# A change to a kernel

A Trainium2 kernel in raw Bass. Each change is traced through the code before it is run; then its result is given, and at the end why.

## The inputs

From the reference program:

~~~python
kernel_name = 'mk_gnn_resnorm_d4_gnn_r32_a80f78'
~~~

The reference program's inputs, by name, type and shape:

~~~text
x: float32 [3125, 128]
src: int32 [100000]
dst: int32 [100000]
edge_attr_64: float32 [100000, 64]
edge_weight: float32 [100000]
node_type_100: int32 [3125]
L0_gnn_Ws: float32 [5, 128, 128]
L0_gnn_bs: float32 [5, 128]
L1_gnn_W1: float32 [128, 128]
L1_gnn_as1: float32 [4, 32]
L1_gnn_ad1: float32 [4, 32]
L1_gnn_b1: float32 [128]
L1_gnn_W2: float32 [128, 128]
L1_gnn_as2: float32 [4, 32]
L1_gnn_ad2: float32 [4, 32]
L1_gnn_b2: float32 [128]
L1_gnn_W3: float32 [128, 128]
L1_gnn_as3: float32 [1, 128]
L1_gnn_ad3: float32 [1, 128]
L1_gnn_b3: float32 [128]
L2_gnn_emb: float32 [100, 128]
L2_gnn_Wd: float32 [64, 128]
L2_gnn_bd: float32 [128]
L2_gnn_Wc: float32 [256, 128]
L2_gnn_bc: float32 [128]
L3_gnn_W1: float32 [128, 128]
L3_gnn_b1: float32 [128]
L3_gnn_W2: float32 [128, 128]
L3_gnn_b2: float32 [128]
~~~

## The kernel

This version passes the check below. Parts that the changes do not touch are left out, as marked.

~~~python
from contextlib import ExitStack
import numpy as np
import concourse.bass as bass
from concourse import mybir
P = 128
N, E, D = 3125, 100000, 128
NB = -(-N // P)
NP_ = NB * P
T = 784
EP = P * T
SLOTS = 4
CT = 14
CT0 = 7
# ... lines 14 to 16 left out
GB = 3
NG = -(-NB // GB)
NL0 = 5
# ... lines 20 to 25 left out
CSCALE = 2.0 ** 40
GSZ, SSZ = 1904, 1904
PASSES = [dict(kind="first", H=0, RW=2 * D, W=D, CT=CT0)]
PASSES += [dict(kind="max", H=0, RW=D, W=D, CT=CT) for _ in range(NL0 - 1)]
PASSES += [dict(kind="gat", H=h, RW=D + 2 * h, W=D + 2 * h, CT=CT) for h in (4, 4)]
NPASS = len(PASSES)
for k, ps in enumerate(PASSES):
# ... lines 33 to 35 left out
    ps["chunk_base"] = SLOTS * ps["slot_base"]
CF = 8
# ... lines 38 to 43 stand in the diff
    ALU, ACT, AX = mybir.AluOpType, mybir.ActivationFunctionType, mybir.AxisListType
    ctx = ExitStack()
    with ctx:
        def sb(name, shape, dt=fp32):
            return ctx.enter_context(nc.sbuf_tensor(name, shape, dt))
        def sem(name):
            return ctx.enter_context(nc.semaphore(name))
        def dram(name, shape):
            return nc.dram_tensor(name, shape, fp32, kind="Internal").ap()
        table = {w: dram(f"table{w}", (NP_, w)) for w in (2 * D, D, D + 8)}
        runs = {w: dram(f"runs{w}", (EP, w)) for w in (D, D + 8)}
        adj = dram("adj", (NP_, NP_))
        runs_cf = dram("runs_cf", (EP, D))
        starts_ad = {h: dram(f"starts_ad{h}", (EP, h)) for h in (4,)}
        src_i = sb("src_i", [P, T + SLOTS * CT], i32)
# ... lines 59 to 62 left out
        idx = [sb(f"idx{b}", [P, CT], i32) for b in range(SLOTS)]
# ... lines 64 to 66 left out
        S = [S_all[:, b * SSZ:(b + 1) * SSZ] for b in range(SLOTS)]
        X = sb("X", [P, NB, D])
        XRES = sb("XRES", [P, NB, D])
        R = sb("R", [P, NB * (D + 8)])
        Hx = sb("Hx", [P, NB * (D + 8)])
        dst_i = Hx[:, 0:T].bitcast(i32)
        xT = sb("xT", [P, NP_])
        aggT = sb("aggT", [P, NP_])
        AGG = S_all[:, 0:NB * D].rearrange("p (b d) -> p b d", d=D)
        ad_e = sb("ad_e", [P, 4, NP_ // 4])
        ident = sb("ident", [P, P])
# ... lines 78 to 80 left out
        bias = sb("bias", [P, NDENSE, D])
# ... lines 82 to 92 left out
        ea_all = aux[:, 2 * CT0 * P:]
# ... lines 94 to 112 left out
        nodes = sb("nodes", [P, 16, NB])
        nodes_i = sb("nodes_i", [P, 3, NB], i32)
# ... lines 115 to 131 left out
        ec = sb("ec", [P, CT, 4])
        mbuf = sb("mbuf", [P, CT + 1, 4])
        mp = sb("mp", [P, CT, 4])
# ... lines 135 to 140 stand in the diff
        PS = ctx.enter_context(nc.psum_tensor("PS", [P, 8, 512], fp32))
        (N_CNT, N_END, N_START, N_DEG, N_HAS, N_DINV, N_P, N_T0, N_T1, N_FREE, N_HI, N_BLK) = range(12)
        (N_POS, N_MAX, N_ROW1, N_ROW2, N_NEG, N_SELF, N_INV, N_E1) = (N_CNT, N_END, N_START, N_P, N_T0, N_T1, N_FREE, N_HI)
# ... lines 144 to 147 left out
        chain_v = sem("chain_v")
# ... lines 149 to 172 left out
        x_ready = sem("x_ready")
        xT_ps = sem("xT_ps")
        xT_sb = sem("xT_sb")
        h_ps = sem("h_ps")
        h_sb = sem("h_sb")
        agg_ready = sem("agg_ready")
        aggT_ps = sem("aggT_ps")
        aggT_sb = sem("aggT_sb")
        table_stored = sem("table_stored")
        ad_scattered = sem("ad_scattered")
        ad_first = sem("ad_first")
        ad_loaded = sem("ad_loaded")
        idx_staged = [sem(f"idx_staged{b}") for b in range(SLOTS)]
# ... lines 186 to 201 left out
        fix_in = sem("fix_in")
        fix_arg = sem("fix_arg")
# ... lines 204 to 210 stand in the diff
        ln_std = sem("ln_std")
        item_idx = sem("item_idx")
# ... lines 213 to 244 left out
        acc_T = sem("acc_T")
        acc_used = sem("acc_used")
# ... lines 247 to 249 left out
        gcn_T = sem("gcn_T")
        gcn_out = sem("gcn_out")
        out_ready = sem("out_ready")
        out_stored = sem("out_stored")
        def rows(buf, w):
            return buf[:, 0:NB * w].rearrange("p (b w) -> p b w", w=w)
        def node_rows(ap):
# ... lines 257 to 262 stand in the diff
            return G[b][:, 0:ps["CT"] * ps["RW"]].rearrange("p (t w) -> p t w", w=ps["RW"])
        def s_rows(b, ps):
            return S[b][:, 0:ps["CT"] * ps["W"]].rearrange("p (t w) -> p t w", w=ps["W"])
        def s_cf(b):
            return S[b][:, CT0 * D:2 * CT0 * D].rearrange("p (t w) -> p t w", w=D)
        def ps_rows(bank, g, w):
            return PS[:, bank, 0:w * len(blocks(g))].rearrange("p (b w) -> p b w", w=w)
# ... lines 270 to 281 left out
            slot = adj_slot(q)[0]
            return (G_all, S_all)[slot // 2][:, (slot % 2) * NP_:(slot % 2 + 1) * NP_]
# ... lines 284 to 291 stand in the diff
        def _(sp):
            nonlocal N_SETUP
            def load(dst, src):
                nonlocal N_SETUP
                N_SETUP += 1
                sp.dma_start(dst, src).then_inc(setup_in, 16)
# ... lines 298 to 321 left out
            def load_ea(c, b):
                sp.dma_start(ea[b][:, :], ea_view[:, bass.ds(c * CT0 * NRBF, CT0 * NRBF)]).then_inc(ea_in[b], 16)
            for b in range(SLOTS):
                load_ea(b, b)
            sp.wait_ge(zero_ready, 1)
            for h in (4,):
                sp.dma_start(starts_ad[h].rearrange("(p t) h -> p (t h)", t=T), ad_e[:, :, :].rearrange("p h t -> p (h t)")[:, 0:T * h]).then_inc(zero_stored, 16)
            sp.wait_ge(emb_rows, 16 * NB)
            sp.dma_start(node_rows(table[2 * D])[:, :, D:2 * D], AGG[:, :, :]).then_inc(emb_stored, 16)
# ... lines 331 to 338 stand in the diff
                    sp.dma_start(R[:, 0:T * H], starts_ad[H].rearrange("(p t) h -> p (t h)", t=T)).then_inc(ad_loaded, 16)
                run_view = runs[w].rearrange("(p t) w -> p (t w)", t=T)
                cf_view = runs_cf.rearrange("(p t) w -> p (t w)", t=T)
                def store_block(item):
                    blk = sp.value_load(item_blk[0:1, bass.ds(item, 1)], min_val=0, max_val=NB - 1)
                    ends = sp.value_load(item_last[0:1, bass.ds(item, 1)], min_val=0, max_val=1)
                    sp.wait_ge(item_added, NBANK * item + NBANK)
                    sp.dma_start(adj.rearrange("(b p) d -> p b d", p=P)[:, :, bass.ds(blk * P, P)],
                                 counts.rearrange("p (b d) -> p b d", d=P), cond=ends).then_inc(item_stored, 16)
                def store(i, last=False):
                    for b in range(SLOTS):
# ... lines 350 to 352 left out
                        sp.wait_ge(chunk_done[b], base + i + 1)
                        sp.dma_start(run_view[:, bass.ds(c * ct * w, ct * w)], S[b][:, 0:ct * w]).then_inc(run_stored[b], 16)
                        if ps["kind"] == "first":
                            sp.dma_start(cf_view[:, bass.ds(c * ct * w, ct * w)], S[b][:, ct * w:2 * ct * w]).then_inc(run_stored[b], 16)
                        if ps["kind"] == "first":
                            if not last:
                                sp.wait_ge(ea_ps, c + 1)
                                load_ea(c + SLOTS, b)
                if k == 1:
                    sp.wait_ge(item_tab, 1)
                store(0)
# ... lines 364 to 369 stand in the diff
                    pass
                elif q < NB + 2:
                    sp.wait_ge(adj_used, q - 1)
                elif q < 2 * NB:
                    sp.wait_ge(pair_w, q - NB - 1)
                elif q < 2 * NB + SLOTS:
                    sp.wait_ge(pair_w, NB)
# ... lines 377 to 387 stand in the diff
            def link(ins):
                nonlocal count
                count += 1
                ins.then_inc(chain_g, 1)
                gp.wait_ge(chain_g, count)
# ... lines 393 to 400 left out
            C = D // 4
# ... lines 402 to 413 left out
            def gather(dst, src, ix, s):
                gp.indirect_dma_start(out=dst, out_offset=None, in_=src,
                                      in_offset=bass.IndirectOffsetOnAxis(ap=ix, axis=0)).then_inc(s, 16)
            gp.wait_ge(setup_in, 16 * N_SETUP)
            for b in range(NB):
                gather(AGG[:, b, :], A["L2_gnn_emb"], ztype[:, b:b + 1], emb_rows)
            gp.wait_ge(p_ready, 1)
            for b in range(NB):
                if b >= SLOTS:
                    gp.wait_ge(ends_used, b - SLOTS + 1)
                gather(G[b % SLOTS][:, 0:T].bitcast(i32), A["dst"].rearrange("(p t) -> p t", t=T),
                       nodes_i[:, 2, b:b + 1], ends_rows[b % SLOTS])
            gp.wait_ge(ends_used, NB)
# ... lines 427 to 444 stand in the diff
                        gr = g_rows(b, ps)
                        if not (first and k == 0):
                            gp.wait_ge(chunk_done[b], base + i)
                        gp.wait_ge(idx_staged[b], base + i + 1)
                        gp.sem_inc(go, 1)
# ... lines 450 to 455 left out
                n0 = k + (1 if k else 0)
                for b in range(SLOTS):
                    stored = 16 * (base + ps["ITER"] + PASSES[0]["ITER"])
                    gp.wait_ge(run_stored[b], stored)
                for r, fx in seams:
                    gather(fx[:, 0:w], r, edge_i[:, 0:1], fix_in)
                gp.wait_ge(fix_new, k + 1)
                for r, fx in seams:
                    gp.indirect_dma_start(out=r, out_offset=bass.IndirectOffsetOnAxis(ap=edge_i[:, 1:2], axis=0),
                                          in_=fx[:, 0:w], in_offset=None,
                                          bounds_check=EP - 1, oob_is_err=False).then_inc(fix_out, 16)
# ... lines 467 to 476 stand in the diff
                        for half, m in ((0, P), (1, NSLOT - P)):
                            gather(rows_a[2 * q + half][0:m, :].bitcast(i32), edges, edge_i[0:m, 3 + half:4 + half], item_rows)
                    nc.gpsimd.iota(iota_n, pattern=[[1, NP_]], base=0, channel_multiplier=0).then_inc(iota_ready, 1)
            gp.wait_ge(min_ready, 1)
            nc.gpsimd.memset(den_sum, 0.0).then_inc(den_clear, 1)
            gp.wait_ge(den_clear, 1)
            for m in range(NB):
                gp.wait_ge(pair_w, m + 1)
                if m:
                    gp.wait_ge(pair_den, m)
                nc.gpsimd.tensor_tensor(den_sum, den_sum, soft_w[m % 2], ALU.add).then_inc(pair_den, 1)
        @block.scalar
        def _(act):
# ... lines 490 to 493 left out
            def weight(dst, src):
# ... lines 495 to 497 left out
                nc.scalar.copy(dst, src).then_inc(w_sb, 1)
            for l in range(NL0):
                weight(WR[:, l, 0:D], PS[:, 4, 0:D])
            for j, h in enumerate((4, 4, 1)):
                weight(wT[:, :], PS[:, 4, 0:D])
# ... lines 503 to 528 stand in the diff
                        if kind == "first":
# ... lines 530 to 532 left out
                            for hf, m in ((0, 4), (1, 3)):
                                ins = nc.scalar.copy(eaT[0:NRBF, b % 2, hf * 512:hf * 512 + m * P], PS[0:NRBF, hf, 0:m * P])
                            ins.then_inc(ea_sb, 1)
                        if kind == "gat":
# ... lines 537 to 545 stand in the diff
                        chunk_work(i)
                i = ps["ITER"] - 1
                for b in range(SLOTS):
# ... lines 549 to 555 left out
                    if kind == "gat":
# ... lines 557 to 562 stand in the diff
                    nc.scalar.activation(EE[0:H, :, :], DD[0:H, :, :], ACT.Exp).then_inc(tail_exp, 1)
# ... lines 564 to 581 stand in the diff
            act.wait_ge(rows_sb, 2)
            hx = rows(Hx, WIDTH[GAT3])
            for m in range(NB):
# ... lines 585 to 589 left out
                nc.scalar.activation(soft_w[m % 2], dst_row[1], ACT.Exp, bias=nodes[:, N_NEG, m:m + 1]).then_inc(pair_exp, 1)
            act.wait_ge(pair_mm, NB)
            act.wait_ge(pair_max, NB)
# ... lines 593 to 607 stand in the diff
            pe.wait_ge(part_ready, 1)
            nc.tensor.matmul(PS[:, 5, 0:P], small[:, 1:2].to_broadcast([P, P]), ident[:, :], start=True, stop=True)
            nc.tensor.matmul(PS[:, 5, P:P + 1], shift[:, :], small[:, 1:2], start=True, stop=True).then_inc(part_rows, 1)
            pe.wait_ge(flag_ready, 1)
            nc.tensor.matmul(PS[:, 5, 2 * P:3 * P], small[:, 8:9].to_broadcast([P, P]), ident[:, :], start=True, stop=True).then_inc(flag_rows, 1)
# ... lines 613 to 627 left out
            nc.tensor.matmul(PS[:, 6, 0:NB], wrap[:, :], nd(N_T1), start=False, stop=True).then_inc(start_ps, 1)
# ... lines 629 to 637 stand in the diff
                        ins = nc.tensor.transpose(PS[:, g % 2, n * P:(n + 1) * P], src[:, b, :], ident[:, :])
                    ins.then_inc(xT_ps, 1)
# ... lines 640 to 642 left out
            def product(d, g):
                w = WIDTH[d]
                pe.wait_ge(xT_sb, NG * d + g + 1)
                if NG * d + g >= 2:
                    pe.wait_ge(h_sb, NG * d + g - 1)
# ... lines 648 to 652 left out
                ins.then_inc(h_ps, 1)
            for k, ps in enumerate(PASSES):
# ... lines 655 to 660 stand in the diff
                        for t in range(GE):
# ... lines 662 to 666 left out
                if kind_max(ps):
# ... lines 668 to 688 left out
                    if k > 1:
                        pe.wait_ge(h_sb, NG * (k + 1))
# ... lines 691 to 693 left out
                if kind == "first":
                    pe.wait_ge(h_sb, NG)
                    def filters(i, first=False):
                        for b in range(SLOTS):
# ... lines 698 to 701 left out
                            pe.sem_inc(go, 1)
# ... lines 703 to 734 left out
                if H:
                    nc.tensor.transpose(PS[:, 6, P:P + H], dV[0:H, 0:P], ident[0:H, 0:H])
                    ins = nc.tensor.transpose(PS[:, 6, 2 * P:2 * P + H], mV[0:H, 0:P], ident[0:H, 0:H])
# ... lines 738 to 752 stand in the diff
            pe.wait_ge(min_one, 1)
# ... lines 754 to 770 left out
            hx = rows(Hx, WIDTH[GAT3])
# ... lines 772 to 783 left out
            for g in range(NG):
                if g >= 2:
                    pe.wait_ge(acc_used, g - 1)
# ... lines 787 to 792 stand in the diff
                dense(d)
                pe.wait_ge(h_sb, NG * (d + 1))
# ... lines 795 to 803 left out
                pe.sem_inc(gcn_ps, 1)
                pe.wait_ge(gcn_sb, r + 1)
                for g in range(NG):
                    if g >= 2:
                        pe.wait_ge(gcn_out, r * NG + g - 1)
                    for n, b in enumerate(blocks(g)):
                        ins = nc.tensor.transpose(PS[:, g % 2, n * P:(n + 1) * P], xT[:, b * P:(b + 1) * P], ident[:, :])
                    ins.then_inc(gcn_T, 1)
                pe.wait_ge(gcn_out, (r + 1) * NG)
        @block.vector
        def _(dve):
            vec = nc.vector
            count = 0
            def link(ins):
                nonlocal count
                count += 1
                ins.then_inc(chain_v, 1)
                dve.wait_ge(chain_v, count)
            def tt(o, a, b, op):
                return vec.tensor_tensor(o, a, b, op)
            def ts(o, a, s1, s2, op0, op1=None):
                return vec.tensor_scalar(o, a, s1, s2, op0, op1) if op1 is not None else vec.tensor_scalar(o, a, s1, None, op0)
            link(vec.memset(ad_e[:, :, :], 0.0))
            vec.memset(src_i[:, T:T + SLOTS * CT], 0).then_inc(zero_ready, 1)
# ... lines 828 to 968 left out
            dve.wait_ge(hi_ps, 1)
# ... lines 970 to 1013 stand in the diff
                if H:
# ... lines 1015 to 1026 left out
                def one_hot(item, t):
                    ts(dst_hot[:, t, :], iota_n[:, 0:P], item_dst[:, t, bass.ds(item, 1)], CSCALE, ALU.is_equal, ALU.mult)
                    ts(src_hot[t], iota_n, item_src[:, t, bass.ds(item, 1)], None, ALU.is_equal).then_inc(hot_ready, 1)
                def add_bank(item, j):
                    n = min(512, NP_ - 512 * j)
                    own = counts[:, 512 * j:512 * j + n]
                    vec.scalar_tensor_tensor(own, own, item_keep[:, bass.ds(item, 1)], PS[:, j, 0:n], ALU.mult, ALU.add).then_inc(item_added, 1)
                def chunk(i, b, first):
# ... lines 1035 to 1048 left out
                    dve.wait_ge(gathered[b], ps["gath_base"] + 16 * ct * (i + 1))
# ... lines 1050 to 1098 left out
                    else:
# ... lines 1100 to 1118 left out
                        C = D // H
# ... lines 1120 to 1139 left out
                with dve.Fori(1, it) as i:
                    for b in range(SLOTS):
                        chunk(i, b, False)
                        if kind == "first":
                            dve.wait_ge(chunk_done[b], i + 1)
                            dve.sem_inc(filt_used, 1)
# ... lines 1146 to 1153 left out
                else:
# ... lines 1155 to 1158 left out
                    tt(DD[0:H, 1, :], prevm[0:H, :], mV[0:H, 1:P + 1], ALU.subtract).then_inc(tail_arg, 1)
# ... lines 1160 to 1172 left out
                else:
# ... lines 1174 to 1176 left out
                    tt(fxm[:, 1, 0:H], cm, fxm[:, 2, 0:H], ALU.subtract).then_inc(fix_arg, 1)
                    dve.wait_ge(fix_exp, k - 4)
                    hv = lambda a: a.rearrange("p (h c) -> p h c", h=H)
                    bc = lambda a: a.unsqueeze(2).to_broadcast([P, H, D // H])
                    link(tt(hv(FX[:, 0:D]), hv(FX[:, 0:D]), bc(fxe[:, 0, 0:H]), ALU.mult))
                    link(tt(hv(FX2[:, 0:D]), hv(PS[:, 6, 0:P]), bc(fxe[:, 1, 0:H]), ALU.mult))
                    link(tt(FX[:, 0:D], FX[:, 0:D], FX2[:, 0:D], ALU.add))
                    link(tt(FX[:, D:D + H], FX[:, D:D + H], fxe[:, 0, 0:H], ALU.mult))
# ... lines 1185 to 1233 stand in the diff
            vec.tensor_reduce(small[:, 20:21], a_s, AX.X, ALU.min).then_inc(min_ready, 1)
            dve.wait_ge(min_T, 1)
            vec.tensor_reduce(small[0:1, 21:22], PS[0:1, 7, 0:P], AX.X, ALU.min).then_inc(min_one, 1)
# ... lines 1237 to 1240 left out
            for m in range(NB):
                adj_wait(dve, m)
                vec.scalar_tensor_tensor(big_max, adj_tile(m), nodes[:, N_POS, m:m + 1], big_max, ALU.min, ALU.max).then_inc(adj_used, 1)
                dve.wait_ge(adj_used, m + 1)
            dve.sem_inc(max_ready, 1)
            for g in range(NG):
                bs = slice(blocks(g)[0], blocks(g)[-1] + 1)
                dve.wait_ge(max_T, g + 1)
                vec.tensor_reduce(nodes[:, N_MAX, bs], ps_rows(g % 2, g, D), AX.X, ALU.max).then_inc(max_used, 1)
# ... lines 1250 to 1256 left out
            vec.scalar_tensor_tensor(nd(N_ROW2), a_d, 0.2, nd(N_MAX), ALU.mult, ALU.subtract).then_inc(rows_ready, 1)
            link(tt(nd(N_E1), a_s, a_d, ALU.add))
            link(vec.scalar_tensor_tensor(nd(N_E1), nd(N_E1), 0.2, nd(N_E1), ALU.mult, ALU.max))
            tt(nd(N_SELF), nd(N_E1), nd(N_MAX), ALU.subtract).then_inc(self_arg, 1)
# ... lines 1261 to 1269 left out
            link(vec.scalar_tensor_tensor(nd(N_INV), PS[:, 7, 0:NB], 1.0 / CSCALE, nd(N_SELF), ALU.mult, ALU.add))
            link(ts(nd(N_INV), nd(N_INV), 1e-16, None, ALU.add))
# ... lines 1272 to 1309 stand in the diff
    def padded(a, n, fill=0):
# ... lines 1311 to 1325 left out
~~~

## The check

Each version is built for the chip and then run in the instruction-level simulator with its race detector on. The run must end, and the outputs must be finite and agree with the reference within bounds. A version can fail by a data race, a semaphore race, a deadlock, NaN or inf, wrong values, a read of memory that it has not written, or a refusal by the build. The simulator fills memory that was never written with NaN and refuses most reads of bytes that still belong to an earlier tile.

## Change 1, to the kernel above

~~~diff
--- before.py
+++ after.py
@@ -38,6 +38,7 @@
 NDENSE = 11
 DENSE_OF_PASS = [0, 1, 2, 3, 4, 5, 6]
 GAT3 = 7
+POST = [range(0, 4), range(4, 7), range(7, NG)]
 WIDTH = [D] * 5 + [D + 8, D + 8, D + 2] + [D] * 3
 def program(nc, A, out):
     fp32, i32, i16, bf16 = mybir.dt.float32, mybir.dt.int32, mybir.dt.int16, mybir.dt.bfloat16
@@ -135,6 +136,7 @@
         dc = sb("dc", [P, 2, CT, 4])
         pc = sb("pc", [P, 2, CT, 4])
         tmpr = sb("tmpr", [P, D])
+        tmpg = ea_all[:, 8 * NB * 4:8 * NB * 4 + GB * D].rearrange("p (b d) -> p b d", d=D)
         stats = ea_all[:, NP_ // 2:NP_ // 2 + 6 * NB].rearrange("p (b s) -> p b s", s=6)
         mv = sb("mv", [P, NB, 2])
         na = ea_all[:, 0:8 * NB * 4].rearrange("p (q n) -> p q n", q=8)
@@ -204,7 +206,9 @@
         fix_exp = sem("fix_exp")
         fix_new = sem("fix_new")
         fix_out = sem("fix_out")
-        end_in = sem("end_in")
+        end_in = [sem(f"end_in{g}") for g in range(NG)]
+        cf_in = sem("cf_in")
+        cf_ready = sem("cf_ready")
         post_arg = sem("post_arg")
         post_exp = sem("post_exp")
         ln_var = sem("ln_var")
@@ -257,6 +261,8 @@
             return ap.rearrange("(b p) w -> p b w", p=P)
         def blocks(g):
             return range(GB * g, min(NB, GB * g + GB))
+        def span(g):
+            return slice(blocks(g)[0], blocks(g)[-1] + 1)
         def src_of(d):
             return XRES if d in (0, 5, 8, 9) else X
         def g_rows(b, ps):
@@ -284,8 +290,6 @@
         def adj_wait(eng, q):
             slot, n = adj_slot(q)
             eng.wait_ge(adj_in[slot], 16 * n)
-        def end_gathers(k):
-            return 16 * NB * (k + 2)
         block = ctx.enter_context(nc.Block())
         N_SETUP = 0
         @block.sync
@@ -331,8 +335,9 @@
             for k, ps in enumerate(PASSES):
                 ct, w, H, base = ps["CT"], ps["W"], ps["H"], ps["slot_base"]
                 d = DENSE_OF_PASS[k]
-                sp.wait_ge(h_sb, NG * (d + 1))
-                sp.dma_start(node_rows(table[ps["RW"]])[:, :, 0:WIDTH[d]], rows(Hx, WIDTH[d])).then_inc(table_stored, 16)
+                for g in range(NG):
+                    sp.wait_ge(h_sb, NG * d + g + 1)
+                    sp.dma_start(node_rows(table[ps["RW"]])[:, span(g), 0:WIDTH[d]], rows(Hx, WIDTH[d])[:, span(g), :]).then_inc(table_stored, 16)
                 if H:
                     j = k - 5
                     sp.wait_ge(ad_scattered, 16 * NB * (j + 1))
@@ -364,6 +369,7 @@
                 with sp.Fori(1, ps["ITER"] - 1) as i:
                     store(i)
                 store(ps["ITER"] - 1, last=True)
+            n_out = 0
             sp.wait_ge(h_sb, NG * (GAT3 + 1))
             for q in range(4 * NB):
                 if q < 2:
@@ -377,11 +383,17 @@
                 else:
                     sp.wait_ge(adj_used, q - NB - SLOTS + 1)
                 sp.dma_start(adj_tile(q), adj[(q % NB) * P:(q % NB + 1) * P, :]).then_inc(adj_in[adj_slot(q)[0]], 16)
-            sp.wait_ge(out_ready, 1)
-            full = N // P
-            sp.dma_start(out[0:full * P, :].rearrange("(b p) d -> p b d", p=P), X[:, 0:full, :]).then_inc(out_stored, 16)
-            sp.dma_start(out[full * P:N, :], X[0:N - full * P, full, :]).then_inc(out_stored, 16)
-            sp.wait_ge(out_stored, 32)
+            for g in range(NG):
+                sp.wait_ge(out_ready, g + 1)
+                a, n = blocks(g)[0] * P, min(N - blocks(g)[0] * P, len(blocks(g)) * P)
+                full = n // P
+                if full:
+                    sp.dma_start(out[a:a + full * P, :].rearrange("(b p) d -> p b d", p=P), X[:, blocks(g)[0]:blocks(g)[0] + full, :]).then_inc(out_stored, 16)
+                    n_out += 1
+                if n % P:
+                    sp.dma_start(out[a + full * P:a + n, :], X[0:n % P, blocks(g)[0] + full, :]).then_inc(out_stored, 16)
+                    n_out += 1
+            sp.wait_ge(out_stored, 16 * n_out)
         @block.gpsimd
         def _(gp):
             count = 0
@@ -427,18 +439,19 @@
             gp.wait_ge(nodes_ready, 1)
             for k, ps in enumerate(PASSES):
                 ct, w, H, base, rw = ps["CT"], ps["W"], ps["H"], ps["slot_base"], ps["RW"]
-                gp.wait_ge(table_stored, 16 * (k + 1))
                 if k == 0:
                     gp.wait_ge(emb_stored, 16)
                 if H:
-                    j = k - 5
-                    gp.wait_ge(h_sb, NG * (DENSE_OF_PASS[k] + 1))
                     gp.wait_ge(zero_stored, 16)
                     hv = rows(Hx, rw)
                     for b in range(NB):
+                        if b % GB == 0:
+                            gp.wait_ge(h_sb, NG * DENSE_OF_PASS[k] + b // GB + 1)
                         gp.indirect_dma_start(out=starts_ad[H], out_offset=bass.IndirectOffsetOnAxis(ap=nodes_i[:, 1, b:b + 1], axis=0),
                                               in_=hv[:, b, D + H:D + 2 * H], in_offset=None,
                                               bounds_check=EP - 1, oob_is_err=False).then_inc(ad_scattered, 16)
+                gp.wait_ge(table_stored, 16 * NG * (k + 1))
+                if H:
                     gather(ad0[:, 0:rw], table[rw], edge_i[:, 2:3], ad_first)
                 def gathers(i, first=False):
                     for b in range(SLOTS):
@@ -467,10 +480,10 @@
                 gp.wait_ge(fix_out, 16 * (n0 + len(seams)))
                 rv = rows(R, w)
                 for b in range(NB):
-                    gather(rv[:, b, :], runs[w], nodes_i[:, 0, b:b + 1], end_in)
+                    gather(rv[:, b, :], runs[w], nodes_i[:, 0, b:b + 1], end_in[b // GB])
                 if k == 0:
                     for b in range(NB):
-                        gather(AGG[:, b, :], runs_cf, nodes_i[:, 0, b:b + 1], end_in)
+                        gather(AGG[:, b, :], runs_cf, nodes_i[:, 0, b:b + 1], cf_in)
                     gp.wait_ge(item_idx, 1)
                     for q, name in enumerate(("src", "dst")):
                         edges = A[name].rearrange("(g e) -> g e", e=GE * P)
@@ -503,26 +516,35 @@
                 weight(WR[:, 5 + j, D:D + 2 * h], PS[:, 4, 0:2 * h])
             act.wait_ge(deg_ready, 1)
             nc.scalar.activation(nd(N_T0), nd(N_T0), ACT.Sqrt).then_inc(dinv_root, 1)
-            def transposed(d, dst, ps_sem, sb_sem, n0):
-                for g in range(NG):
-                    m = P * len(blocks(g))
-                    act.wait_ge(ps_sem, n0 + g + 1)
-                    if g == 0 and d >= 1 and sb_sem is xT_sb:
-                        act.wait_ge(h_ps, NG * d)
-                    nc.scalar.copy(dst[:, GB * P * g:GB * P * g + m], PS[:, g % 2, 0:m]).then_inc(sb_sem, 1)
-            n_tail = n_fix = n_soft = n_post = n_ln = 0
-            def norm_root():
+            def transposed(dst, ps_sem, sb_sem, g, n0):
+                m = P * len(blocks(g))
+                act.wait_ge(ps_sem, n0 + g + 1)
+                if g == 0 and sb_sem is xT_sb and n0:
+                    act.wait_ge(h_ps, n0)
+                nc.scalar.copy(dst[:, GB * P * g:GB * P * g + m], PS[:, g % 2, 0:m]).then_inc(sb_sem, 1)
+            n_tail = n_fix = n_ln = 0
+            def norms(d=None):
                 nonlocal n_ln
-                n_ln += 1
-                act.wait_ge(ln_var, n_ln)
-                nc.scalar.activation(mv[:, :, 1], mv[:, :, 1], ACT.Sqrt).then_inc(ln_std, 1)
+                for g in range(NG + 1):
+                    if g < NG:
+                        act.wait_ge(ln_var, n_ln + g + 1)
+                        nc.scalar.activation(mv[:, span(g), 1], mv[:, span(g), 1], ACT.Sqrt).then_inc(ln_std, 1)
+                    if g and d is not None:
+                        transposed(xT, xT_ps, xT_sb, g - 1, NG * d)
+                n_ln += NG
+            def layer_function(f, k, g):
+                act.wait_ge(agg_ready, NG * (k if k < NL0 - 1 else k - 1) + g + 1)
+                nc.scalar.activation(X[:, span(g), :], X[:, span(g), :], f).then_inc(x_ready, 1)
+                transposed(xT, xT_ps, xT_sb, g, NG * (k + 1))
+            def stage(ct, i, b):
+                nc.scalar.copy(idx[b][:, 0:ct], src_i[:, bass.ds((i * SLOTS + b) * ct, ct)]).then_inc(idx_staged[b], 1)
+            for b in range(SLOTS):
+                stage(CT0, 0, b)
+            for g in range(NG):
+                transposed(xT, xT_ps, xT_sb, g, 0)
             for k, ps in enumerate(PASSES):
                 ct, H, base, kind = ps["CT"], ps["H"], ps["slot_base"], ps["kind"]
-                d = DENSE_OF_PASS[k]
-                transposed(d, xT, xT_ps, xT_sb, NG * d)
                 gbase = ps["gath_base"]
-                def stage(i, b):
-                    nc.scalar.copy(idx[b][:, 0:ct], src_i[:, bass.ds((i * SLOTS + b) * ct, ct)]).then_inc(idx_staged[b], 1)
                 def chunk_work(i):
                     for b in range(SLOTS):
                         c = i * SLOTS + b
@@ -537,9 +559,7 @@
                             act.wait_ge(soft_arg, (k - 5) * SLOTS * ps["ITER"] + c + 1)
                             nc.scalar.activation(pc[:, :, :, 0:H], dc[:, :, :, 0:H], ACT.Exp).then_inc(soft_exp, 1)
                         act.wait_ge(gathered[b], gbase + 16 * ct * (i + 1))
-                        stage(i + 1, b)
-                for b in range(SLOTS):
-                    stage(0, b)
+                        stage(ct, i + 1, b)
                 chunk_work(0)
                 if ps["ITER"] > 2:
                     with act.Fori(1, ps["ITER"] - 1) as i:
@@ -557,6 +577,8 @@
                         act.wait_ge(soft_arg, (k - 5) * SLOTS * ps["ITER"] + c + 1)
                         nc.scalar.activation(pc[:, :, :, 0:H], dc[:, :, :, 0:H], ACT.Exp).then_inc(soft_exp, 1)
                     act.wait_ge(gathered[b], gbase + 16 * ct * (i + 1))
+                    if k + 1 < NPASS:
+                        stage(PASSES[k + 1]["CT"], 0, b)
                 if kind == "gat":
                     n_tail += 1
                     act.wait_ge(tail_arg, n_tail)
@@ -564,18 +586,20 @@
                     n_fix += 1
                     act.wait_ge(fix_arg, n_fix)
                     nc.scalar.activation(fxe[:, :, 0:H], fxm[:, 0:2, 0:H], ACT.Exp).then_inc(fix_exp, 1)
-                    n_post += 1
-                    act.wait_ge(post_arg, n_post)
-                    nc.scalar.activation(na[:, 4:6, 0:NB * H], na[:, 2:4, 0:NB * H], ACT.Exp).then_inc(post_exp, 1)
-                if kind in ("first", "max") and k < NL0 - 1:
-                    n_post += 0
-                    act.wait_ge(agg_ready, k + 2)
-                    nc.scalar.activation(X[:, :, :], X[:, :, :], ACT.Silu).then_inc(x_ready, 1)
+                    for q, groups in enumerate(POST):
+                        act.wait_ge(post_arg, len(POST) * (k - 5) + q + 1)
+                        cs = slice(span(groups[0]).start * H, span(groups[-1]).stop * H)
+                        nc.scalar.activation(na[:, 4:6, cs], na[:, 2:4, cs], ACT.Exp).then_inc(post_exp, 1)
+                        for g in groups:
+                            layer_function(ACT.Relu, k, g)
+                elif k < NL0 - 1:
+                    for g in range(NG):
+                        layer_function(ACT.Silu, k, g)
+                else:
+                    norms(k + 1)
                 if k == 0:
-                    transposed(0, aggT, aggT_ps, aggT_sb, 0)
-                if k == 4:
-                    norm_root()
-            transposed(GAT3, xT, xT_ps, xT_sb, NG * GAT3)
+                    for g in range(NG):
+                        transposed(aggT, aggT_ps, aggT_sb, g, 0)
             for j in range(2):
                 act.wait_ge(rows_ps, j + 1)
                 nc.scalar.copy(dst_row[j], psum_row()).then_inc(rows_sb, 1)
@@ -593,15 +617,17 @@
             nc.scalar.copy(xT[:, :], psum_row()).then_inc(acc_sb, 1)
             act.wait_ge(self_arg, 1)
             nc.scalar.activation(nd(N_SELF), nd(N_SELF), ACT.Exp).then_inc(self_exp, 1)
-            norm_root()
-            transposed(CF, xT, xT_ps, xT_sb, NG * CF)
-            norm_root()
+            norms()
+            for g in range(NG):
+                transposed(xT, xT_ps, xT_sb, g, NG * CF)
+            norms(CF + 1)
             for r in range(2):
-                d = CF + 1 + r
-                transposed(d, xT, xT_ps, xT_sb, NG * d)
                 act.wait_ge(gcn_ps, r + 1)
                 nc.scalar.copy(xT[:, :], psum_row()).then_inc(gcn_sb, 1)
-            norm_root()
+                if r == 0:
+                    for g in range(NG):
+                        transposed(xT, xT_ps, xT_sb, g, NG * (CF + 2))
+            norms()
         @block.tensor
         def _(pe):
             pe.wait_ge(ready_const, 1)
@@ -629,9 +655,9 @@
             nc.tensor.matmul(PS[:, 5, 0:NB], ident[:, P - 1:P].to_broadcast([P, P]), nd(N_CNT), start=True, stop=True).then_inc(hi_ps, 1)
             def dense(d):
                 src, w = src_of(d), WIDTH[d]
-                if d:
-                    pe.wait_ge(x_ready, d)
                 for g in range(NG):
+                    if d:
+                        pe.wait_ge(x_ready, NG * (d - 1) + g + 1)
                     if g >= 2:
                         pe.wait_ge(xT_sb, NG * d + g - 1)
                     for n, b in enumerate(blocks(g)):
@@ -655,6 +681,14 @@
                 H, kind, w = ps["H"], ps["kind"], ps["W"]
                 dense(DENSE_OF_PASS[k])
                 if k == 1:
+                    pe.wait_ge(cf_ready, 1)
+                    for g in range(NG):
+                        if g >= 2:
+                            pe.wait_ge(aggT_sb, g - 1)
+                        for n, b in enumerate(blocks(g)):
+                            ins = nc.tensor.transpose(PS[:, g % 2, n * P:(n + 1) * P], AGG[:, b, :], ident[:, :])
+                        ins.then_inc(aggT_ps, 1)
+                    pe.wait_ge(aggT_sb, NG)
                     pe.wait_ge(h_sb, 2 * NG)
                     pe.wait_ge(item_f, 1)
                     for q in range(2):
@@ -738,15 +772,6 @@
                 ins.then_inc(tail_C, 1)
                 if kind == "max":
                     pe.wait_ge(item_added, NBANK * k * SLOTS * ps["ITER"])
-                if k == 0:
-                    pe.wait_ge(agg_ready, 1)
-                    for g in range(NG):
-                        if g >= 2:
-                            pe.wait_ge(aggT_sb, g - 1)
-                        for n, b in enumerate(blocks(g)):
-                            ins = nc.tensor.transpose(PS[:, g % 2, n * P:(n + 1) * P], AGG[:, b, :], ident[:, :])
-                        ins.then_inc(aggT_ps, 1)
-                    pe.wait_ge(aggT_sb, NG)
             dense(GAT3)
             pe.wait_ge(min_ready, 1)
             nc.tensor.transpose(PS[0:1, 7, 0:P], small[:, 20:21], ident[:, :]).then_inc(min_T, 1)
@@ -787,6 +812,7 @@
                 for n, b in enumerate(blocks(g)):
                     ins = nc.tensor.transpose(PS[:, g % 2, n * P:(n + 1) * P], xT[:, b * P:(b + 1) * P], ident[:, :])
                 ins.then_inc(acc_T, 1)
+            pe.wait_ge(acc_used, NG)
             dense(CF)
             for r in range(2):
                 d = CF + 1 + r
@@ -970,44 +996,51 @@
             item_list()
             has = nd(N_HAS).unsqueeze(2).to_broadcast([P, NB, D])
             n_ln = 0
-            def layer_norm(src, dst, done):
+            def layer_norm(src, dst, done, before=None, d=None):
                 nonlocal n_ln
-                n_ln += 1
-                for b in range(NB):
-                    ins = vec.bn_stats(stats[:, b, :], src[:, b, :])
-                link(ins)
-                for b in range(NB):
-                    ins = vec.bn_aggr(mv[:, b, :], stats[:, b, :])
-                link(ins)
-                ts(mv[:, :, 1], mv[:, :, 1], 1e-5, None, ALU.add).then_inc(ln_var, 1)
-                link(tt(src[:, :, :], src[:, :, :], mv[:, :, 0:1].to_broadcast([P, NB, D]), ALU.subtract))
-                dve.wait_ge(ln_std, n_ln)
-                link(vec.reciprocal(stats[:, :, 0], mv[:, :, 1]))
-                tt(dst[:, :, :], src[:, :, :], stats[:, :, 0:1].to_broadcast([P, NB, D]), ALU.mult).then_inc(done, 1)
-                return n_ln
-            def dense_out(d):
+                for g in range(NG + 2):
+                    if g < NG:
+                        if before:
+                            before(g)
+                        bs = span(g)
+                        for b in blocks(g):
+                            ins = vec.bn_stats(stats[:, b, :], src[:, b, :])
+                        link(ins)
+                        for b in blocks(g):
+                            ins = vec.bn_aggr(mv[:, b, :], stats[:, b, :])
+                        link(ins)
+                        ts(mv[:, bs, 1], mv[:, bs, 1], 1e-5, None, ALU.add).then_inc(ln_var, 1)
+                        link(tt(src[:, bs, :], src[:, bs, :], mv[:, bs, 0:1].to_broadcast([P, len(blocks(g)), D]), ALU.subtract))
+                    if 1 <= g <= NG:
+                        bs, n = span(g - 1), len(blocks(g - 1))
+                        dve.wait_ge(ln_std, n_ln + g)
+                        link(vec.reciprocal(stats[:, bs, 0], mv[:, bs, 1]))
+                        tt(dst[:, bs, :], src[:, bs, :], stats[:, bs, 0:1].to_broadcast([P, n, D]), ALU.mult).then_inc(done, 1)
+                    if g >= 2 and d is not None:
+                        dense_out(d, g - 2)
+                n_ln += NG
+            def dense_out(d, g):
                 hx = rows(Hx, WIDTH[d])
-                for g in range(NG):
-                    bs = blocks(g)
-                    dve.wait_ge(h_ps, NG * d + g + 1)
-                    p = ps_rows(2 + (NG * d + g) % 2, g, WIDTH[d])
-                    o = hx[:, bs[0]:bs[-1] + 1, :]
-                    if d in (5, 6, 7):
-                        ins = vec.tensor_copy(o, p)
-                    elif d >= 9:
-                        ins = tt(o, p, nodes[:, N_DINV, bs[0]:bs[-1] + 1].unsqueeze(2).to_broadcast([P, len(bs), D]), ALU.mult)
-                    else:
-                        ins = tt(o, p, bias[:, d:d + 1, :].to_broadcast([P, len(bs), D]), ALU.add)
-                    ins.then_inc(h_sb, 1)
+                bs = blocks(g)
+                dve.wait_ge(h_ps, NG * d + g + 1)
+                p = ps_rows(2 + (NG * d + g) % 2, g, WIDTH[d])
+                o = hx[:, span(g), :]
+                if d in (5, 6, 7):
+                    ins = vec.tensor_copy(o, p)
+                elif d >= 9:
+                    ins = tt(o, p, nodes[:, N_DINV, span(g)].unsqueeze(2).to_broadcast([P, len(bs), D]), ALU.mult)
+                else:
+                    ins = tt(o, p, bias[:, d:d + 1, :].to_broadcast([P, len(bs), D]), ALU.add)
+                ins.then_inc(h_sb, 1)
+            for g in range(NG):
+                dense_out(0, g)
             for k, ps in enumerate(PASSES):
                 kind, ct, w, H, rw, base = ps["kind"], ps["CT"], ps["W"], ps["H"], ps["RW"], ps["slot_base"]
                 it = ps["ITER"]
                 d = DENSE_OF_PASS[k]
-                if k >= 1:
-                    dve.wait_ge(table_stored, 16 * k)
-                    if k > 5:
-                        dve.wait_ge(ad_scattered, 16 * NB * (k - 5))
-                dense_out(d)
+                if k == 1:
+                    dve.wait_ge(cf_in, 16 * NB)
+                    tt(AGG[:, :, :], AGG[:, :, :], has, ALU.mult).then_inc(cf_ready, 1)
                 if k == 1:
                     dve.wait_ge(aggT_ps, NG)
                     staircase()
@@ -1185,49 +1218,65 @@
                     link(tt(FX2[:, D:D + H], PS[:, 6, P:P + H], fxe[:, 1, 0:H], ALU.mult))
                     link(tt(FX[:, D:D + H], FX[:, D:D + H], FX2[:, D:D + H], ALU.add))
                     vec.tensor_copy(fm, fxm[:, 2, 0:H]).then_inc(fix_new, 1)
-                dve.wait_ge(end_in, end_gathers(k))
+                dve.wait_ge(table_stored, 16 * NG * (k + 1))
+                if H:
+                    dve.wait_ge(ad_scattered, 16 * NB * (k - 4))
                 rv = rows(R, w)
-                if k == 0:
-                    tt(AGG[:, :, :], AGG[:, :, :], has, ALU.mult).then_inc(agg_ready, 1)
-                if kind in ("first", "max"):
-                    if k < NL0 - 1:
-                        tt(X[:, :, :], rv, has, ALU.mult).then_inc(agg_ready, 1)
-                    else:
-                        link(tt(X[:, :, :], rv, has, ALU.mult))
-                        link(tt(X[:, :, :], X[:, :, :], XRES[:, :, :], ALU.add))
-                        layer_norm(X, XRES, x_ready)
+                def arrived(g):
+                    dve.wait_ge(end_in[g], 16 * len(blocks(g)) * (k + 1))
+                def has_of(g):
+                    return has[:, span(g), :]
+                if k < NL0 - 1:
+                    for g in range(NG + 1):
+                        if g < NG:
+                            arrived(g)
+                            tt(X[:, span(g), :], rv[:, span(g), :], has_of(g), ALU.mult).then_inc(agg_ready, 1)
+                        if g:
+                            dense_out(k + 1, g - 1)
+                elif not H:
+                    def residual(g):
+                        arrived(g)
+                        link(tt(X[:, span(g), :], rv[:, span(g), :], has_of(g), ALU.mult))
+                        link(tt(X[:, span(g), :], X[:, span(g), :], XRES[:, span(g), :], ALU.add))
+                    layer_norm(X, XRES, x_ready, residual, k + 1)
                 else:
                     hx = rows(Hx, rw)
-                    nh = NB * H
-                    v3 = lambda q: na[:, q, 0:nh].rearrange("p (b h) -> p b h", h=H)
+                    v3 = lambda q, bs=slice(0, NB): na[:, q, bs.start * H:bs.stop * H].rearrange("p (b h) -> p b h", h=H)
+                    C = D // H
+                    v4d = lambda a: a.rearrange("p b (h c) -> p b h c", h=H)
                     hasH = nd(N_HAS).unsqueeze(2).to_broadcast([P, NB, H])
                     link(tt(v3(0), hx[:, :, D:D + H], hx[:, :, D + H:D + 2 * H], ALU.add))
                     link(vec.scalar_tensor_tensor(v3(1), v3(0), 0.2, v3(0), ALU.mult, ALU.max))
-                    link(tt(v3(6), rv[:, :, D + H:D + 2 * H], hasH, ALU.mult))
                     link(ts(v3(7), hasH, BIG, -BIG, ALU.mult, ALU.add))
-                    link(tt(v3(6), v3(6), v3(7), ALU.add))
-                    link(tt(v3(0), v3(6), v3(1), ALU.max))
-                    link(tt(v3(2), v3(6), v3(0), ALU.subtract))
-                    tt(v3(3), v3(1), v3(0), ALU.subtract).then_inc(post_arg, 1)
-                    dve.wait_ge(post_exp, k - 4)
-                    link(tt(v3(4), v3(4), hasH, ALU.mult))
-                    link(tt(v3(7), rv[:, :, D:D + H], v3(4), ALU.mult))
-                    link(tt(v3(7), v3(7), v3(5), ALU.add))
-                    link(ts(v3(7), v3(7), 1e-16, None, ALU.add))
-                    link(vec.reciprocal(v3(7), v3(7)))
-                    link(tt(v3(4), v3(4), v3(7), ALU.mult))
-                    link(tt(v3(5), v3(5), v3(7), ALU.mult))
-                    C = D // H
-                    v4d = lambda a: a.rearrange("p b (h c) -> p b h c", h=H)
-                    bc = lambda q: v3(q).unsqueeze(3).to_broadcast([P, NB, H, C])
-                    link(tt(v4d(X[:, :, :]), v4d(rv[:, :, 0:D]), bc(4), ALU.mult))
-                    link(tt(v4d(rv[:, :, 0:D]), v4d(hx[:, :, 0:D]), bc(5), ALU.mult))
-                    link(tt(X[:, :, :], X[:, :, :], rv[:, :, 0:D], ALU.add))
-                    link(tt(X[:, :, :], X[:, :, :], bias[:, d:d + 1, :].to_broadcast([P, NB, D]), ALU.add))
-                    ts(X[:, :, :], X[:, :, :], 0.0, None, ALU.max).then_inc(x_ready, 1)
-            dve.wait_ge(table_stored, 16 * NPASS)
-            dve.wait_ge(ad_scattered, 16 * NB * 2)
-            dense_out(GAT3)
+                    for q, groups in enumerate(POST):
+                        bs = slice(span(groups[0]).start, span(groups[-1]).stop)
+                        v = lambda q: v3(q, bs)
+                        hs = hasH[:, bs, :]
+                        for g in groups:
+                            arrived(g)
+                        link(tt(v(6), rv[:, bs, D + H:D + 2 * H], hs, ALU.mult))
+                        link(tt(v(6), v(6), v(7), ALU.add))
+                        link(tt(v(0), v(6), v(1), ALU.max))
+                        link(tt(v(2), v(6), v(0), ALU.subtract))
+                        tt(v(3), v(1), v(0), ALU.subtract).then_inc(post_arg, 1)
+                        dve.wait_ge(post_exp, len(POST) * (k - 5) + q + 1)
+                        link(tt(v(4), v(4), hs, ALU.mult))
+                        link(tt(v(7), rv[:, bs, D:D + H], v(4), ALU.mult))
+                        link(tt(v(7), v(7), v(5), ALU.add))
+                        link(ts(v(7), v(7), 1e-16, None, ALU.add))
+                        link(vec.reciprocal(v(7), v(7)))
+                        link(tt(v(4), v(4), v(7), ALU.mult))
+                        link(tt(v(5), v(5), v(7), ALU.mult))
+                        for g in groups:
+                            gs, n = span(g), len(blocks(g))
+                            bc = lambda q: v3(q, gs).unsqueeze(3).to_broadcast([P, n, H, C])
+                            tt(v4d(X[:, gs, :]), v4d(rv[:, gs, 0:D]), bc(4), ALU.mult)
+                            link(tt(v4d(tmpg[:, 0:n, :]), v4d(hx[:, gs, 0:D]), bc(5), ALU.mult))
+                            link(tt(X[:, gs, :], X[:, gs, :], tmpg[:, 0:n, :], ALU.add))
+                            tt(X[:, gs, :], X[:, gs, :], bias[:, k:k + 1, :].to_broadcast([P, n, D]), ALU.add).then_inc(agg_ready, 1)
+                            if g:
+                                dense_out(k + 1, g - 1)
+                    dense_out(k + 1, NG - 1)
             dve.wait_ge(h_sb, NG * (GAT3 + 1))
             hx = rows(Hx, WIDTH[GAT3])
             a_s, a_d = hx[:, :, D], hx[:, :, D + 1]
@@ -1272,38 +1321,40 @@
             link(vec.reciprocal(nd(N_INV), nd(N_INV)))
             link(tt(nd(N_SELF), nd(N_SELF), nd(N_INV), ALU.mult))
             link(ts(nd(N_INV), nd(N_INV), 1.0 / CSCALE, None, ALU.mult))
-            for g in range(NG):
-                bs = slice(blocks(g)[0], blocks(g)[-1] + 1)
-                nb = len(blocks(g))
-                dve.wait_ge(acc_T, g + 1)
-                tt(X[:, bs, :], ps_rows(g % 2, g, D), nodes[:, N_INV, bs].unsqueeze(2).to_broadcast([P, nb, D]), ALU.mult).then_inc(acc_used, 1)
             own = rows(R, D)
             link(tt(own, hx[:, :, 0:D], nd(N_SELF).unsqueeze(2).to_broadcast([P, NB, D]), ALU.mult))
-            dve.wait_ge(acc_used, NG)
-            link(tt(X[:, :, :], X[:, :, :], own, ALU.add))
-            link(tt(X[:, :, :], X[:, :, :], bias[:, GAT3:GAT3 + 1, :].to_broadcast([P, NB, D]), ALU.add))
-            link(tt(X[:, :, :], X[:, :, :], XRES[:, :, :], ALU.add))
-            layer_norm(X, XRES, x_ready)
-            dense_out(CF)
+            def attention_out(g):
+                bs, nb = span(g), len(blocks(g))
+                dve.wait_ge(acc_T, g + 1)
+                link(tt(X[:, bs, :], ps_rows(g % 2, g, D), nodes[:, N_INV, bs].unsqueeze(2).to_broadcast([P, nb, D]), ALU.mult))
+                dve.sem_inc(acc_used, 1)
+                link(tt(X[:, bs, :], X[:, bs, :], own[:, bs, :], ALU.add))
+                link(tt(X[:, bs, :], X[:, bs, :], bias[:, GAT3:GAT3 + 1, :].to_broadcast([P, nb, D]), ALU.add))
+                link(tt(X[:, bs, :], X[:, bs, :], XRES[:, bs, :], ALU.add))
+            layer_norm(X, XRES, x_ready, attention_out)
+            for g in range(NG):
+                dense_out(CF, g)
             dve.wait_ge(h_sb, NG * (CF + 1))
-            link(tt(X[:, :, :], rows(Hx, D), XRES[:, :, :], ALU.add))
-            layer_norm(X, XRES, x_ready)
-            for r in range(2):
-                d = CF + 1 + r
-                dense_out(d)
-                hx = rows(Hx, D)
-                for g in range(NG):
-                    bs = slice(blocks(g)[0], blocks(g)[-1] + 1)
-                    nb = len(blocks(g))
-                    dve.wait_ge(gcn_T, r * NG + g + 1)
-                    link(vec.scalar_tensor_tensor(X[:, bs, :], ps_rows(g % 2, g, D), 1.0 / CSCALE, hx[:, bs, :], ALU.mult, ALU.add))
-                    link(tt(X[:, bs, :], X[:, bs, :], nodes[:, N_DINV, bs].unsqueeze(2).to_broadcast([P, nb, D]), ALU.mult))
-                    tt(X[:, bs, :], X[:, bs, :], bias[:, d:d + 1, :].to_broadcast([P, nb, D]), ALU.add).then_inc(gcn_out, 1)
-                dve.wait_ge(gcn_out, NG * (r + 1))
-                if r == 0:
-                    dve.sem_inc(x_ready, 1)
-            link(tt(XRES[:, :, :], X[:, :, :], XRES[:, :, :], ALU.add))
-            layer_norm(XRES, X, out_ready)
+            def gated_out(g):
+                link(tt(X[:, span(g), :], rows(Hx, D)[:, span(g), :], XRES[:, span(g), :], ALU.add))
+            layer_norm(X, XRES, x_ready, gated_out, CF + 1)
+            def gcn_sum(r, g):
+                d, bs, nb = CF + 1 + r, span(g), len(blocks(g))
+                dve.wait_ge(gcn_T, r * NG + g + 1)
+                link(vec.scalar_tensor_tensor(X[:, bs, :], ps_rows(g % 2, g, D), 1.0 / CSCALE, rows(Hx, D)[:, bs, :], ALU.mult, ALU.add))
+                link(tt(X[:, bs, :], X[:, bs, :], nodes[:, N_DINV, bs].unsqueeze(2).to_broadcast([P, nb, D]), ALU.mult))
+                tt(X[:, bs, :], X[:, bs, :], bias[:, d:d + 1, :].to_broadcast([P, nb, D]), ALU.add).then_inc(gcn_out, 1)
+            for g in range(NG):
+                gcn_sum(0, g)
+            dve.wait_ge(gcn_out, NG)
+            dve.sem_inc(x_ready, NG)
+            for g in range(NG):
+                dense_out(CF + 2, g)
+            def last_out(g):
+                gcn_sum(1, g)
+                dve.wait_ge(gcn_out, NG + g + 1)
+                link(tt(XRES[:, span(g), :], X[:, span(g), :], XRES[:, span(g), :], ALU.add))
+            layer_norm(XRES, X, out_ready, last_out)
 def kernel(**inputs):
     import concourse.bacc as bacc
     from concourse.bass_utils import run_bass_kernel_spmd
~~~

### Trace

1. Hunks in order.
 - `POST` splits the 9 groups 0-3, 4-6, 7-8 (NB=25, GB=3, NG=9; group 8 has one block).
 - `tmpg` is a new view, columns 800:1184 of `ea_all`.
 - `end_in` becomes nine semaphores; `cf_in` and `cf_ready` are new. `span(g)` replaces `end_gathers`.
 - SP stores the table per group (`table_stored` 144 a pass) and the output per group.
 - GpSimd scatters per group, waits `table_stored` later, and counts the cf gathers on `cf_in`.
 - Scalar stages `idx` one pass ahead and works per group on xT, sqrt, Silu and Relu.
 - Tensor waits `x_ready` per group, moves the AGG transposes into pass 1 and adds an `acc_used` wait.
 - Vector pipelines `layer_norm`, `dense_out`, attention post-processing and the tail, and moves its `table_stored`/`ad_scattered` waits to the pass end.

2. `tmpg`: `na` takes 0:800 and `stats` 1600:1750 of `ea_all`, so 800:1184 meets neither and lies below a column already used. Its writer is the linked multiply; the linked add reads it before the next group writes. Lines 94-112 may hold other views of `aux`; they are left out.

3. `x_ready` totals: passes 0-3 give 9 each from Scalar (36), pass 4 gives 9 from Vector (45), passes 5 and 6 from Scalar (63), then 72, 81, and `sem_inc(x_ready, NG)` makes 90. Tensor waits `NG*(d-1)+g+1`: d=5 needs 37..45, d=7 55..63, d=10 82..90. These match. Scalar and Vector never increment it concurrently: Vector reaches the pass 4 norm only after `h_ps` of d=4, which needed 36.

4. `agg_ready`: passes 0-3 reach 36, pass 4 adds none, so k=5 waits 4*9+g+1, exactly `k-1`. k=6 follows with 45+g+1.

5. Does the Silu pipeline deadlock? At trip g Vector does `agg_ready` for g, then `dense_out(k+1, g-1)`. Trip 1: groups 0 and 1 are out, then it waits for product 0. Scalar does group 0, waits `xT_ps`, copies, then group 1. Tensor can reach product 0 provided its loop lags products by at most one group. The lines placing `product` (640-642) are left out; `product` itself waits `xT_sb` for its own group and `h_sb` two groups back, which suits that lag. Group 8 ends with `dense_out(k+1, 8)`, needing only earlier increments. No printed line forms a cycle.

6. `layer_norm`: at trip g Vector gives `ln_var` n+g+1, waits `ln_std` n+g (the root of g-1), publishes g-1, then does `dense_out` g-2. Scalar at trip g roots g, then copies transpose g-1. Product g-2 needs at most transposes of g-1, published in the same trip. Trip 9 does group 8's scaling and `dense_out` 7, trip 10 `dense_out` 8. Both `n_ln` counters run 0, 9, 18, 27. The square root writes `mv` column 1 while Vector reads column 0, so the elements are disjoint.

7. Can the attention post block deadlock over `POST`? For q=0, g=3: Vector issues `agg_ready` 3, then `dense_out(2)`, which needs transposes of 3 at most. Scalar finishes transpose 3 before `post_arg` of q=1, and Tensor has transposed 3 without needing group 4. Vector then produces `post_arg` 2 and waits for `post_exp` 2. No cycle arises.

8. Does `dense_out(k+1, g-1)` overwrite `Hx` rows still needed? For k=5 both widths are 136, and group g-1 has been consumed. For k=6 the new width is 130: writes stop at 390g, while group g starts at 408g. Scores from columns D onward went into `na` first. DMA readers of the old `Hx` are closed by `dve.wait_ge(table_stored, 16 * NG * (k + 1))` and `ad_scattered, 16 * NB * (k - 4)`, i.e. 400 and 800.

9. `Hx` and R against DMA. SP stores and GpSimd scatters wait `h_sb` for their own group; later groups occupy other columns in the same layout. SP's load into R in pass 6 follows all nine `h_sb` of d=6. The final `dense_out` follows the last `rv` reads. Vector's FIFO order covers the one unlinked multiply, since a linked multiply follows it; the Trainium skill's PSUM page calls that engine's queue strict FIFO.

10. Do shared DMA counts allow an early pass? The Trainium skill's DMA page warns that two DMAs in flight on one semaphore can fill a partial count. `table_stored` is awaited only at 144(k+1), everything issued so far; `end_in[g]` at 16*len*(k+1), again the whole total. `cf_in` waits 400 of 400. The next pass's DMAs come only after consumption.

11. AGG in pass 1 lives in `S_all`. GpSimd gathers it after `run_stored`; Vector waits `cf_in`, scales, gives `cf_ready`, then waits `aggT_ps` NG before its chunks. Tensor's `dense(1)` ends with a product needing `xT_sb` 18, so banks 0 and 1 are free for the AGG transposes. Scalar copies them after its nine layer functions, and Tensor waits `aggT_sb` NG.

12. Staging: each pass still stages ITER times per slot. The first of the next pass follows `gathered[b]` of the last chunk, so no gather still reads `idx[b]`. The very first stage sits after `deg_ready`, which descends from gathers issued after `setup_in`. `h_ps` at `n0` protects xT from products of the previous layer.

13. PSUM at the tail. `attention_out` reads banks 0 and 1; the added `pe.wait_ge(acc_used, NG)` keeps `dense(CF)` off them, and `acc_used` rises only after a linked read. `gcn_sum` keeps the `gcn_out` pacing; the second round transposes only after Scalar's `gcn_sb`. Banks 2 and 3 are paced by `h_sb`.

14. Does `own` in R move too early? It now precedes the `acc_T` waits. Its inputs `hx` and `N_SELF` are ready, and pass 6 has finished with R. Any alias of R in the pair phase would be in lines left out; none is printed.

15. Tail values: `gated_out(g)` reads `Hx` and XRES of group g before group g-2 of `Hx` or g-1 of XRES is replaced. `last_out` uses X before `layer_norm` rewrites it. Output: groups 0-7 store 384 rows each, group 8 has n=53, full=0, one DMA of 53 rows; `n_out` is 9 and the wait is 144.

16. Forecast: no printed line yields a fault. The riskiest new access is `dense_out(7, g-1)` writing `Hx` under the pass 6 reads; 390g against 408g and the two pass-end waits close it. The remaining doubt is hidden aliases and lines 640-642. A pass is expected.

Verdict before the run: it passes the check (chance of passing: 77 in 100).

### Result

The version passed the check.

## Why change 1 passed

A near version failed with a data race:

~~~text
PsumBankConflict: PSUM bank conflict (core 0): DVE READ(PS) and the earlier PE WRITE(PS) both use PSUM bank 1, partitions 0-31, and nothing orders them: the earlier instruction is PE instruction #24762 and engine DVE is only synchronized with PE instructions through #24755.
Prior Instruction I-12732 :  PE Matmult out=[dt.float32@PS_set+768:[[4096, 128], [1, 128]]] in=[dt.float32@ident_set:[[128, 128], [1, 128]], dt.float32@XRES_set+640:[[3200, 128], [1, 128]]] start_tensor_calc=True stop_tensor_calc=True is_transpose=True tile_size=(128, 128) tile_position=(0, 0)  update:S[xT_ps]++1
[cut]
~~~

From that version to this one:

~~~diff
--- before.py
+++ after.py
@@ -813,4 +813,5 @@
                     ins = nc.tensor.transpose(PS[:, g % 2, n * P:(n + 1) * P], xT[:, b * P:(b + 1) * P], ident[:, :])
                 ins.then_inc(acc_T, 1)
+            pe.wait_ge(acc_used, NG)
             dense(CF)
             for r in range(2):
~~~

The easiest break was PSUM banks 0 and 1 at the start of `dense(CF)`. In Tensor's acc loop, `pe.wait_ge(acc_used, g - 1)` at g=8 asks only for 7, so groups 7 and 8 may be unread in banks 1 and 0. `dense(CF)` refills those banks at once. Its `x_ready` waits for groups 0 and 1 (64 and 65) no longer help: `layer_norm` publishes them in trips 1 and 2, before `attention_out(7)`. Before the change, `x_ready` came once, after Vector's `dve.wait_ge(acc_used, NG)`.

The added `pe.wait_ge(acc_used, NG)` closes this; each increment follows a linked, finished PSUM read. It does not deadlock, since `norms()` here takes no `d` and needs nothing from Tensor.

The near version lacks only that line. The blamed write at offset 768 is bank 1, third block; its input at `XRES` +640 is block 5, so group 1 of a transpose giving `xT_ps`. The Vector read is unnamed, likely `attention_out(7)`. The gap 24755 to 24762 fits: one group 8 transpose, then three and three.

The rule, from the message and the Trainium skill's PSUM page, is that two engines must be kept apart in one bank and quadrant.

The trace in hindsight. The forecast was right. Step 13 decided it: the added `acc_used` wait "keeps `dense(CF)` off them". It did not show the shortfall without the line, 7 of 9 reads awaited. Step 16 ranked `Hx` riskiest (390g against 408g holds); the near run points to step 13's banks instead. Recounted and holding: `x_ready` 36, 45, 63, 72, 81, 90; `ad_scattered` 400 and 800; nine output DMAs, 144. Steps 5 and 11 rest on the unprinted placing of `product`, steps 2 and 14 on unprinted aliases, step 12 on `deg_ready`'s unseen origin. Step 9's queue order says little about completion by itself; the wait on the linked multiply's increment, which comes after the unlinked multiply in the queue, supplies it. The pass settles these doubts for the simulator, not the chip.

To carry over. When a whole-layer semaphore is split into per-group increments, check whether its old wait also proved that another engine had read the last PSUM banks, and count what the remaining waits still cover at the loop's end.
